# A change to a kernel

A Trainium2 kernel in raw Bass. Each change is traced through the code before it is run; then its result is given, and at the end why.

## The inputs

The reference program's inputs, by name, type and shape:

~~~text
x: float32 [4, 32, 32, 768]
L0_conv_Wqkv: float32 [768, 2304]
L0_conv_Wproj: float32 [768, 768]
L0_conv_bproj: float32 [768]
L0_conv_rel_pos_h: float32 [63, 64]
L0_conv_rel_pos_w: float32 [63, 64]
L1_conv_qkv_w: float32 [768, 2304]
L1_conv_qkv_b: float32 [2304]
L1_conv_proj_w: float32 [768, 768]
L1_conv_proj_b: float32 [768]
L1_conv_rel_pos_h: float32 [95, 64]
L1_conv_rel_pos_w: float32 [95, 64]
~~~

## The kernel

This version passes the check below. Parts that the changes do not touch are left out, as marked.

~~~python
from contextlib import ExitStack
import concourse.bass as bass
from concourse import mybir
F32 = mybir.dt.float32
F32R = mybir.dt.float32r
ALU = mybir.AluOpType
ACT = mybir.ActivationFunctionType
AX_X = mybir.AxisListType.X
P = 128
LAYERS, B, HW, C = 2, 4, 32, 768
S = HW * HW
HEADS, HD = 12, 64
PAIRS = HEADS // 2
CT = C // P
GROUPS = 32
HALF = 512
WC = 256
QKV_CHUNKS, PROJ_CHUNKS = 3 * C // WC, C // WC
CHUNKS = QKV_CHUNKS + PROJ_CHUNKS
SCALE = HD ** -0.5
EPS = 1e-5
STEPS = 8
AHEAD = 2
PROBS = 4
BA, BB, BH, BW = 4, 2, 8, 16
CHANNELS = slice(0, P, 2)
REL_W, REL_H = slice(1, P, 4), slice(3, P, 8)
MAX_ROW = 7
MAX_REL = [slice(1, P, 4), slice(3, P, 4)]
SET = 4
VH, VL = STEPS * (HD + 1), STEPS * HD
VHEAD = VH + VL
REL_BANKS = (0, 1, 2, 3, 6, 7)
ROWS = HW // 2
RECIPS = 2 * 16 * PAIRS
K_PLACE = (2, 2, 0, 1, 3, 2)
V_PLACE = (0, 1, 2, 3, 0, 3)
FIRST_MAX = {(3, 4): (0, 0), (3, 5): (0, 1), (4, 0): (0, 2), (5, 0): (0, 3), (4, 1): (0, 4), (5, 1): (0, 5), (4, 2): (0, 6),
             (5, 2): (0, 7), (5, 3): (1, 0), (4, 4): (1, 1), (4, 5): (1, 2), (5, 4): (1, 3)}
V_ORDER = [(d, k) for d in range(4) for k in range(CT)] + [(d, k) for k in range(4) for d in (4, 5)] + [
    (d, k) for d in (4, 5) for k in (4, 5)]
STAGED = [("q", m) for m in range(CT)] + [("k", 0), ("r", 0), ("r", 1), ("k", 1), ("r", 2), ("k", 2), ("r", 3), ("k", 3),
                                          ("r", 4), ("k", 4), ("r", 5), ("k", 5)]
NSTAGED = len(STAGED)
LATE = 3
ORDER = ["SSMABC"] * LATE + ["SSARBCM", "SSABMC"] + ["SSMABC"] * 3
def two_layers(nc, x, wqkv, wproj, qk_bias, v_bias, proj_bias, by_row, by_col, code_max, code_score, ident, member, member_t,
               result):
    with ExitStack() as ctx:
        def sb(name, shape, dt=F32):
            return ctx.enter_context(nc.sbuf_tensor(name, shape, dt))
        def sem(name):
            return ctx.enter_context(nc.semaphore(name))
        sums_dram = nc.dram_tensor("sums_scratch", (LAYERS * B, HEADS, S), F32, kind="Internal").ap()
        recips_dram = nc.dram_tensor("recips_scratch", (LAYERS * B, HEADS, S), F32, kind="Internal").ap()
        split_dram = {what: nc.dram_tensor(what + "_scratch", (PAIRS, P, 2, S), F32, kind="Internal").ap() for what in "qkr"}
        PART = {"q": (1, 0), "k": (0, 1), "r": (0, 1)}
        col_dram = nc.dram_tensor("col_scratch", (LAYERS, P, HW, P), F32, kind="Internal").ap()
        max_code_dram = nc.dram_tensor("max_code_scratch", (HD, S), F32, kind="Internal").ap()
        score_code_dram = nc.dram_tensor("score_code_scratch", (HD, S), F32, kind="Internal").ap()
        state = nc.dram_tensor("state_scratch", ((LAYERS + 1) * B, C, S), F32, kind="Internal").ap()
        R = sb("R", [P, 27 * S], F32R)
        def rtile(i, count=1):
            return R[:, i * S:(i + count) * S]
# ... lines 65 to 74 left out
        def wsplit(slot, low):
            o = (12 if slot else 15) * S + low * CT * WC
            return R[:, o:o + CT * WC].rearrange("p (k n) -> p k n", k=CT)
# ... lines 78 to 83 left out
        with nc.sbuf_tensor("images", [P, HEADS * VHEAD], F32) as images:
            pass
        V = sb("V", [P, HEADS * VHEAD], F32R)
        v_heads = V[:, :].rearrange("p (h r) -> p h r", h=HEADS)
        xT = images[:, 0:CT * S].rearrange("p (m s) -> p m s", m=CT)
# ... lines 89 to 91 left out
        def v_high(h):
            return V[:, h * VHEAD:h * VHEAD + VH].rearrange("p (t c) -> p t c", c=HD + 1)
        def v_low(h):
            return V[:, h * VHEAD + VH:(h + 1) * VHEAD].rearrange("p (t c) -> p t c", c=HD)
# ... lines 96 to 117 left out
        ps = ctx.enter_context(nc.psum_tensor("ps", [P, 8, HALF], F32))
        def D(i):
            return ps[:, 2 * i:2 * i + 2, :].rearrange("p a n -> p (a n)")
        own = [slice(0, HD), slice(HD, P)]
        consts = sem("consts")
# ... lines 123 to 125 left out
        x_loaded = sem("x_loaded")
        resid_loaded = sem("resid_loaded")
        y_done = sem("y_done")
        copied = sem("copied")
        codes_copied = sem("codes_copied")
        w_loaded = [sem("w_loaded0"), sem("w_loaded1")]
        primed = sem("primed")
        gate = sem("gate")
# ... lines 134 to 159 left out
        score_codes = [sem("score_codes0"), sem("score_codes1")]
# ... lines 161 to 173 left out
        pv_done = sem("pv_done")
# ... lines 175 to 188 left out
        def stage_at(what, m):
            z = STAGED.index((what, m))
            return z, [stage[z % 2][i] for i in PART[what]]
        def stage_free(engine, lb, z):
            engine.wait_ge(stage_stored[z % 2], 16 * (NSTAGED // 2 * lb + z // 2) + 16)
        def bias_out(op, r, on_act):
            at = 2 * (r % ROWS)
            bank = ps[:, REL_BANKS[r % len(REL_BANKS)], 0:2 * CT * HW]
            if r < ROWS:
                a, h = at // BH, at % BH
                out = bias_rows[0:2 * HW, :, :].rearrange("p m (a b n) -> p m a b n", a=BA, b=BB)[:, :, a, :, h * BW:(h + 2) * BW]
                in_ = bank[0:2 * HW].rearrange("p (m b n) -> p m b n", m=CT, b=BB)
            else:
                b, w = at // BW, at % BW
                out = bias_rows[2 * HW:P, :, :].rearrange("p m (a n) -> p (m a) n", a=BA)[:, :, b * BH * BW:(b + 1) * BH * BW]
                out = out.rearrange("p m (h w) -> p m h w", h=BH)[:, :, :, w:w + 2]
                in_ = bank[2 * HW:P].rearrange("p (i m h) -> p m h i", i=2, h=BH)
            return op(out, in_, ACT.Copy) if on_act else op(out, in_)
        @block.sync
        def _(sp):
            for j in range(CT):
                sp.dma_start(first_x[:, j, :], x[0, j * P:(j + 1) * P, :]).then_inc(first_loaded[j], 16)
            def load_chunk(n, layer, j):
                sp.wait_ge(ws_ready, CHUNKS * n + j + 1)
                sp.sem_inc(gate, 1)
                w, c0 = (wqkv, j * WC) if j < QKV_CHUNKS else (wproj, (j - QKV_CHUNKS) * WC)
                src = w[bass.ds(layer, 1), :, c0:c0 + WC].rearrange("a (k p) n -> p (a k) n", p=P)
                sp.dma_start(wraw[:, j % 2, :, :], src).then_inc(w_loaded[j % 2], 16)
            def store_split(lb, what, m):
                z = STAGED.index((what, m))
                sp.wait_ge(lo_staged, NSTAGED * lb + z + 1)
                sp.sem_inc(gate, 1)
                sp.dma_start(split_dram[what][m].rearrange("r l s -> r (l s)"),
                             rtile(23 + 2 * (z % 2), 2).bitcast(F32)).then_inc(stage_stored[z % 2], 16)
            def high_rows(what, p, first, count):
                return split_dram[what][bass.ds(p, 1), first:first + count, PART[what][0], :].rearrange("a r s -> r (a s)")
            def both_rows(what, p, first, count):
                return split_dram[what][bass.ds(p, 1), first:first + count].rearrange("a r l s -> (a r l) s")
            def load_max_ops(e, p):
                sp.dma_start(Qm[e][CHANNELS, :].bitcast(F32), high_rows("q", p, e * HD, HD)).then_inc(max_ops[e], 16)
                for kind in range(2):
                    sp.dma_start(Qm[e][MAX_REL[kind], :].bitcast(F32),
                                 high_rows("r", p, (2 * kind + e) * HW, HW)).then_inc(max_ops[e], 16)
                sp.dma_start(Km[e][CHANNELS, :].bitcast(F32), high_rows("k", p, e * HD, HD)).then_inc(max_ops[e], 16)
            def load_score_ops(e, p):
                sp.dma_start(K1[e][CHANNELS, :].bitcast(F32), high_rows("k", p, e * HD, HD)).then_inc(score_ops[e], 16)
                sp.dma_start(K2[e].bitcast(F32), both_rows("k", p, e * HD, HD)).then_inc(score_ops[e], 16)
                sp.dma_start(Q2[e].bitcast(F32), both_rows("q", p, e * HD, HD)).then_inc(score_ops[e], 16)
            def load_max_codes(e):
                sp.dma_start(Km[e][1:P:2, :].bitcast(F32), max_code_dram).then_inc(max_codes[e], 16)
            def load_score_codes(e):
                sp.dma_start(K1[e][1:P:2, :].bitcast(F32), score_code_dram).then_inc(score_codes[e], 16)
            def load_bias_rows(e, p, a, done):
                first = SET * e + 2 * (a % 2)
                rows = both_rows("r", p, e * HW + a * BH, BH).rearrange("r (a s) -> r a s", a=1)
                sp.dma_start(ring.bitcast(F32)[REL_H, first:first + 2, :], rows.to_broadcast([2 * BH, BB, S])).then_inc(done, 16)
            def load_set(e, p):
                dst = ring.bitcast(F32)[:, SET * e:SET * (e + 1), :]
                src = split_dram["q"][bass.ds(p, 1), e * HD:(e + 1) * HD, PART["q"][0], :].rearrange("a r s -> r a s")
                sp.dma_start(dst[CHANNELS], src.to_broadcast([HD, SET, S])).then_inc(set_loaded[e][0], 16)
                for i in range(2):
                    src = split_dram["r"][bass.ds(p, 1), (2 + e) * HW:(3 + e) * HW].rearrange("a (b r) l s -> (r l) (a b) s", b=BB)
                    sp.dma_start(dst[REL_W, 2 * i:2 * i + 2], src).then_inc(set_loaded[e][i], 16)
                    load_bias_rows(e, p, i, set_loaded[e][i])
            def next_bias_rows(e, p, n, a):
                sp.wait_ge(sc_done, STEPS * n + 2 * a - 2)
                sp.sem_inc(gate, 1)
                load_bias_rows(e, p, a, bias_loaded[e][a - 2])
            def head_rows(dram, lb, h):
                return dram[bass.ds(lb, 1), bass.ds(h, 1), :].rearrange("a h s -> (a h) s")
            def pair_rows(dram, lb, p):
                return dram[bass.ds(lb, 1), bass.ds(2 * p, 2)].rearrange("a h s -> (a h s)").rearrange("(p n) -> p n", p=P)
            def even_sums(lb, p, g):
                sp.wait_ge(out_taken, 4 * g + 4)
                sp.sem_inc(gate, 1)
                sp.dma_start(head_rows(sums_dram, lb, 2 * p),
                             attn[HD:HD + 1, bass.ds(p, 1), :].rearrange("p a s -> p (a s)")).then_inc(sum_stored[0], 16)
            def odd_sums(lb, p, g):
                sp.wait_ge(out_taken, 4 * g + 6)
                sp.sem_inc(gate, 1)
                sp.dma_start(head_rows(sums_dram, lb, 2 * p + 1), odd_out[HD:HD + 1, :]).then_inc(sum_stored[1], 16)
                sp.wait_ge(sum_stored[0], 16 * g + 32)
                sp.sem_inc(gate, 1)
                sp.dma_start(attn[HD:P, bass.ds(p, 1), :].rearrange("p a s -> p (a s)"), odd_out[0:HD, :]).then_inc(out_moved, 16)
            def load_sums(lb, p, g):
                sp.wait_ge(sum_stored[1], 16 * g + 32)
                sp.sem_inc(gate, 1)
                sp.dma_start(rs[:, :], pair_rows(sums_dram, lb, p)).then_inc(rs_loaded, 16)
            def store_recips(lb, p, g):
                sp.wait_ge(rs_ready, g + 1)
                sp.sem_inc(gate, 1)
                sp.dma_start(pair_rows(recips_dram, lb, p), rs[:, :]).then_inc(rs_stored, 16)
            def load_recips(lb, p, g):
                sp.wait_ge(rs_stored, 16 * g + 16)
                sp.sem_inc(gate, 1)
                sp.wait_ge(an_ready, g + 1)
                sp.sem_inc(gate, 1)
                for e in range(2):
                    sp.dma_start(recip[own[e], :], head_rows(recips_dram, lb, 2 * p + e).to_broadcast([HD, S])).then_inc(recip_loaded, 16)
            def pair(lb, p, first=False, max_ahead=True, last=False):
                g = PAIRS * lb + p
                n = 2 * g
                next_bias_rows(0, p, n, 2)
                if first:
                    sp.wait_ge(v_dead, CT * (lb + 1))
                    sp.sem_inc(gate, 1)
                    load_score_codes(1)
                load_score_ops(1, p)
                if not first:
                    odd_sums(lb, p - 1, g - 1)
                next_bias_rows(0, p, n, 3)
                if not first:
                    load_sums(lb, p - 1, g - 1)
                if not last:
                    sp.wait_ge(max_done, STEPS * (n + 2))
                    sp.sem_inc(gate, 1)
                    load_max_ops(1, p + 1)
                else:
                    sp.wait_ge(pv_done, STEPS * (HEADS * lb + 6) + PROBS)
                    sp.sem_inc(gate, 1)
                    sp.wait_ge(copied, 16 * (lb + 2))
                    sp.sem_inc(gate, 1)
                    sp.dma_start(xT[:, :, :], state[bass.ds(lb + 1, 1)].rearrange("a (m p) s -> p (a m) s", p=P)).then_inc(x_loaded, 16)
                if not first:
                    store_recips(lb, p - 1, g - 1)
                    load_recips(lb, p - 1, g - 1)
                if not last:
                    sp.wait_ge(sc_done, STEPS * (n + 1))
                    sp.sem_inc(gate, 1)
                    load_set(0, p + 1)
                next_bias_rows(1, p, n + 1, 2)
                if not last:
                    load_score_ops(0, p + 1)
                even_sums(lb, p, g)
                next_bias_rows(1, p, n + 1, 3)
                if max_ahead:
                    sp.wait_ge(max_done, STEPS * (n + 3))
                    sp.sem_inc(gate, 1)
                    load_max_ops(0, p + 2)
                if not last:
                    sp.wait_ge(sc_done, STEPS * (n + 2))
                    sp.sem_inc(gate, 1)
                    load_set(1, p + 1)
                else:
                    load_chunk(lb, lb // B, QKV_CHUNKS + 2)
            load_chunk(0, 0, 0)
            for dst, src in ((memb, member), (membt, member_t), (idt, ident)):
                sp.dma_start(dst[tuple([slice(None)] * len(dst.shape))], src).then_inc(consts, 16)
            load_chunk(0, 0, 1)
            sp.wait_ge(xs_ready, CT)
            sp.sem_inc(gate, 1)
            sp.dma_start(col_dram, by_col).then_inc(codes_copied, 16)
            sp.dma_start(max_code_dram, code_max).then_inc(codes_copied, 16)
            sp.dma_start(score_code_dram, code_score).then_inc(codes_copied, 16)
            sp.dma_start(state[0:1], x[0:1]).then_inc(copied, 16)
            sp.wait_ge(codes_copied, 48)
            sp.sem_inc(gate, 1)
            with sp.Fori(0, LAYERS * B) as lb:
                layer = lb // B
                sp.dma_start(qkb[:, :], qk_bias[bass.ds(layer, 1)].rearrange("a p m -> p (a m)")).then_inc(small, 16)
                sp.dma_start(vb[:, :], v_bias[bass.ds(layer, 1)].rearrange("a p m -> p (a m)")).then_inc(small, 16)
                sp.dma_start(projb[:, :], proj_bias[bass.ds(layer, 1)].rearrange("a p m -> p (a m)")).then_inc(small, 16)
                load_chunk(lb, layer, 2)
                sp.dma_start(row_table, by_row[bass.ds(layer, 1)].rearrange("a p r n -> p (a r) n")).then_inc(tables, 16)
                sp.dma_start(col_table, col_dram[bass.ds(layer, 1)].rearrange("a p r n -> p (a r) n")).then_inc(tables, 16)
                load_chunk(lb, layer, 3)
                for m in range(CT):
                    store_split(lb, "q", m)
                    if m % 2:
                        load_chunk(lb, layer, m // 2 + 4)
                store_split(lb, "k", 0)
                store_split(lb, "r", 0)
                store_split(lb, "r", 1)
                load_max_codes(0)
                load_score_codes(0)
                sp.wait_ge(stage_stored[0], 16 * (NSTAGED // 2 * lb + 4) + 16)
                sp.sem_inc(gate, 1)
                sp.wait_ge(stage_stored[1], 16 * (NSTAGED // 2 * lb + 4) + 16)
                sp.sem_inc(gate, 1)
                load_max_ops(0, 0)
                load_score_ops(0, 0)
                store_split(lb, "k", 1)
                load_chunk(lb, layer, 7)
                for m in range(2, CT):
                    store_split(lb, "r", m)
                    store_split(lb, "k", m)
                    if m == 3:
                        load_chunk(lb, layer, 8)
                load_chunk(lb, layer, 9)
                ahead = (lb + 1) % B
                sp.dma_start(state[bass.ds(ahead, 1)], x[bass.ds(ahead, 1)]).then_inc(copied, 16)
                sp.wait_ge(v_done, (CT - 1) * lb + 4)
                sp.sem_inc(gate, 1)
                load_max_codes(1)
                load_max_ops(1, 0)
                load_chunk(lb, layer, 10)
                sp.wait_ge(v_dead, CT * lb + 2)
                sp.sem_inc(gate, 1)
                load_set(0, 0)
                sp.wait_ge(max_done, STEPS * (HEADS * lb + 1))
                sp.sem_inc(gate, 1)
                load_max_ops(0, 1)
                for i in range(2):
                    sp.wait_ge(stage_stored[i], 16 * NSTAGED // 2 * (lb + 1) + 16)
                    sp.sem_inc(gate, 1)
                sp.wait_ge(v_dead, CT * lb + 4)
                sp.sem_inc(gate, 1)
                load_set(1, 0)
                pair(lb, 0, first=True)
                with sp.Fori(0, PAIRS - 3) as i:
                    pair(lb, i + 1)
                pair(lb, PAIRS - 2, max_ahead=False)
                pair(lb, PAIRS - 1, max_ahead=False, last=True)
                g = PAIRS * (lb + 1)
                odd_sums(lb, PAIRS - 1, g - 1)
                load_sums(lb, PAIRS - 1, g - 1)
                store_recips(lb, PAIRS - 1, g - 1)
                load_recips(lb, PAIRS - 1, g - 1)
                sp.wait_ge(pv_done, STEPS * HEADS * (lb + 1) + PROBS)
                sp.sem_inc(gate, 1)
                sp.dma_start(resid, state[bass.ds(lb, 1)].rearrange("a (m p) s -> p (a m) s", p=P)).then_inc(resid_loaded, 16)
                following = (lb + 1) % (LAYERS * B) // B
                load_chunk(lb + 1, following, 0)
                load_chunk(lb + 1, following, 1)
                for m in range(CT):
                    sp.wait_ge(y_evac, CT * (lb + 1) + m + 1)
                    sp.sem_inc(gate, 1)
                    for dst in (state[bass.ds(lb + B, 1), m * P:(m + 1) * P, :], result[bass.ds(lb, 1), m * P:(m + 1) * P, :]):
                        sp.dma_start(dst.rearrange("a p s -> p (a s)"), resid[:, m, :]).then_inc(stored, 16)
            sp.wait_ge(stored, 32 * CT * LAYERS * B + 16)
            sp.sem_inc(gate, 1)
        @block.tensor
        def _(pe):
            def three(out, a, b, first, last):
                pe.matmul(out, a[0], b[0], start=first, stop=False)
                pe.matmul(out, a[0], b[1], start=False, stop=False)
                return pe.matmul(out, a[1], b[0], start=False, stop=last)
            def weights_step(slot, m, k, dst):
                cols = slice(m * P, (m + 1) * P)
                for half in range(2):
                    toks = slice(half * HALF, (half + 1) * HALF)
                    last = three(dst[:, toks], (wsplit(slot, 0)[:, k, cols], wsplit(slot, 1)[:, k, cols]),
                                 (xh[k][:, toks], xl[k][:, toks]), k == 0, k == CT - 1)
                return last
            def token_group(slot, half, k, dst):
                for i in range(4):
                    toks = slice((4 * half + i) * P, (4 * half + i + 1) * P)
                    last = three(dst[:, i * WC:(i + 1) * WC], (xh[k][:, toks], xl[k][:, toks]),
                                 (wsplit(slot, 0)[:, k, :], wsplit(slot, 1)[:, k, :]),
                                 k == 0 and i % 2 == 0, k == CT - 1 and i % 2 == 1)
                return last
            def max_tile(e, g, n, j, spare=False, start=False):
                if j == 0:
                    pe.wait_ge(max_ops[e], 64 * (g + 1))
                if not (start and j < 2):
                    pe.wait_ge(max_taken, STEPS * n + j - (1 if spare else 0))
                if j == 0 and not start:
                    pe.wait_ge(row_ready, n)
                dst = D(1) if spare and j % 2 else D(2)
                for half in range(2):
                    ks = slice(half * HALF, (half + 1) * HALF)
                    last = pe.matmul(dst[:, ks], Qm[e][:, j * P:(j + 1) * P], Km[e][:, ks], start=True, stop=True)
                last.then_inc(max_done, 1)
            def max_row(n):
                pe.wait_ge(max_spread, n + 1)
                pe.matmul(ps[0:SET * STEPS, 4, 0:P], nmax_all[:, :, :].rearrange("p v t -> p (v t)"), idt[:, :],
                          start=True, stop=True).then_inc(row_done, 1)
            def scores(e, g, n, u, s, part, guarded=True):
                if part == 0:
                    if u == 0:
                        pe.wait_ge(score_ops[e], 48 * (g + 1))
                        pe.wait_ge(row_loaded[e], 16 * (g + 1 + e))
                    if u in (0, 2):
                        pe.wait_ge(set_loaded[e][u // 2], (48 - 8 * u) * (g + 1))
                    if u in (4, 6):
                        pe.wait_ge(bias_loaded[e][u // 2 - 2], 16 * (g + 1))
                    if guarded:
                        pe.wait_ge(probs_ready, 2 * s - 2)
                ks = slice(u * P, (u + 1) * P)
                for half in range(2):
                    qs = slice(half * HALF, (half + 1) * HALF)
                    out = D(u % 2)[:, qs]
                    if part == 0:
                        pe.matmul(out, K1[e][:, ks], ring[:, SET * e + u % 4, qs], start=True, stop=False)
                    else:
                        last = pe.matmul(out, K2[e][:, ks], Q2[e][:, qs], start=False, stop=True)
                if part == 1:
                    last.then_inc(sc_done, 1)
            def values(h, n, u, s, part):
                vh, vl = v_high(h), v_low(h)
                if part < 2:
                    if part == 0:
                        pe.wait_ge(probs_ready, 2 * (s + 1))
                    if u == 0:
                        pe.wait_ge(out_taken, 2 * n + part + 1)
                    qs = slice(part * HALF, (part + 1) * HALF)
                    pe.matmul(ps[0:HD + 1, 6 + part, :], vh[:, u, :], Ph[u % PROBS][:, qs], start=(u == 0), stop=False)
                    pe.matmul(ps[0:HD, 6 + part, :], vl[:, u, :], Ph[u % PROBS][:, qs], start=False, stop=False)
                else:
                    pe.wait_ge(lo_ready, s + 3)
                    for half in range(2):
                        qs = slice(half * HALF, (half + 1) * HALF)
                        last = pe.matmul(ps[0:HD + 1, 6 + half, :], vh[:, u, :], Pl[u % PROBS][:, qs], start=False, stop=(u == STEPS - 1))
                    last.then_inc(pv_done, 1)
            def pair(lb, p, last_pair):
                g = PAIRS * lb + p
                for t in range(2 * STEPS):
                    e, u = t // STEPS, t % STEPS
                    n, s = 2 * g + e, 2 * STEPS * g + t
                    f = (t + AHEAD) // STEPS
                    part = 0
                    for what in ORDER[u]:
                        if what in "ABC":
                            values(2 * p + e, n, u, s, "ABC".index(what))
                        elif what == "S":
                            if not (last_pair and f == 2):
                                scores(f % 2, g + f // 2, 2 * g + f, (t + AHEAD) % STEPS, s + AHEAD, part)
                                part += 1
                        elif what == "R":
                            if not (last_pair and e == 1):
                                max_row(n + 1)
                        else:
                            h = e + (1 if u < LATE else 2)
                            if not (last_pair and h > 1):
                                max_tile(h % 2, g + h // 2, 2 * g + h, (u - LATE) % STEPS)
            def group_sums(n, value):
                if value == 0:
                    pe.wait_ge(aggr_ready, CT * (n + 1))
                else:
                    pe.wait_ge(norm_dve, 7 * n + 5)
                for c in range(CT):
                    moving = cvar[:, c:c + 1] if value else mv[:, c, 0:1]
                    last = pe.matmul(ps[0:GROUPS, 6, value:value + 1], memb[:, c, :], moving, start=(c == 0), stop=(c == CT - 1))
                last.then_inc(norm_pe, 1)
            def group_spread(n, value):
                if value == 0:
                    pe.wait_ge(norm_dve, 7 * n + 1)
                else:
                    pe.wait_ge(norm_pool, n + 1)
                for c in range(CT):
                    last = pe.matmul(ps[:, 7, CT * value + c:CT * value + c + 1], membt[:, c, :], gstat[:, 2 * value:2 * value + 1], start=True, stop=True)
                last.then_inc(norm_pe, 1)
            pe.wait_ge(consts, 48)
            for value in range(2):
                group_sums(0, value)
                group_spread(0, value)
            with pe.Fori(0, LAYERS * B) as lb:
                def qk_tile(m, dst):
                    if m % 2 == 0:
                        pe.wait_ge(ws_ready, CHUNKS * lb + m // 2 + 3)
                    for k in range(CT):
                        if m == 0:
                            pe.wait_ge(xs_ready, CT * lb + k + 1)
                        last = weights_step(m // 2 % 2, m % 2, k, dst)
                    last.then_inc(mt_done, 1)
                def bias_free(r):
                    pe.wait_ge(rel_dve if r % 2 else rel_act, ROWS * lb + r // 2 + 1)
                def bias_tile(r):
                    bank = ps[:, REL_BANKS[r % len(REL_BANKS)], 0:2 * CT * HW]
                    for i in range(2):
                        at = 2 * (r % ROWS) + i
                        if r < ROWS:
                            moving = qT.rearrange("p m (a b h w) -> p m a b h w", a=BA, b=BB, h=BH)[:, :, at // BH, :, at % BH, :]
                            out = bank[0:2 * HW].rearrange("p (m b i w) -> p m b i w", m=CT, b=BB, i=2)[:, :, :, i, :]
                            table = row_table[:, at, :]
                        else:
                            moving = qTw.rearrange("p m (w h) -> p m w h", w=HW)[:, :, at, :]
                            out = bank[:, i * CT * HW:(i + 1) * CT * HW].rearrange("p (m h) -> p m h", m=CT)
# ... lines 557 to 583 left out
                qk_tile(CT + 5, D(K_PLACE[5]))
                n0 = HEADS * lb
                for d, k in V_ORDER:
                    j = CT + d // 2
                    if d % 2 == 0 and k == 0:
                        pe.wait_ge(ws_ready, CHUNKS * lb + j + 3)
                    if k == 0 and d < 4:
                        pe.wait_ge(lo_staged, NSTAGED * lb + STAGED.index(("k", (2, 3, 5, 4)[d])) + 1)
                    elif k == 0:
                        pe.wait_ge(v_evac, CT * lb + (1 if d == 4 else 4))
                    last = token_group(j % 2, d % 2, k, D(V_PLACE[d]))
                    if d == CT - 1:
                        last.then_inc(v_dead, 1)
                    elif k == CT - 1:
                        last.then_inc(v_done, 1)
                    if (d, k) in FIRST_MAX:
                        h, tile = FIRST_MAX[d, k]
                        if (h, tile) == (0, 0):
                            pe.wait_ge(max_codes[0], 16 * (lb + 1))
                            pe.wait_ge(v_evac, CT * lb + 3)
                        if (h, tile) == (1, 0):
                            pe.wait_ge(max_codes[1], 16 * (lb + 1))
                        max_tile(h, PAIRS * lb, n0 + h, tile, spare=True, start=(h == 0))
                    if (d, k) == (4, 3):
                        max_row(n0)
                pe.wait_ge(v_evac, CT * lb + 5)
                pe.wait_ge(score_codes[0], 16 * (lb + 1))
                for u in range(AHEAD):
                    if u == 1:
                        pe.wait_ge(max_taken, STEPS * (n0 + 1) + 4)
                    for part in range(2):
                        scores(0, PAIRS * lb, n0, u, None, part, guarded=False)
                max_tile(1, PAIRS * lb, n0 + 1, 4)
                pe.wait_ge(v_evac, CT * (lb + 1))
                pe.wait_ge(ones_ready, lb + 1)
                pe.wait_ge(score_codes[1], 16 * (lb + 1))
                pe.sem_inc(gate, 1)
                for p in range(PAIRS):
                    pair(lb, p, p == PAIRS - 1)
                pe.wait_ge(probs_ready, 2 * STEPS * HEADS * (lb + 1))
                def y_step(m, k):
                    last = weights_step((m // 2 + 1) % 2, m % 2, k, D(m % 3))
                    if m == CT - 1:
                        last.then_inc(y_dead, 1)
                    elif k == CT - 1:
                        last.then_inc(y_done, 1)
                for m in range(3):
                    if m % 2 == 0:
                        pe.wait_ge(ws_ready, CHUNKS * lb + QKV_CHUNKS + m // 2 + 3)
                    for k in range(CT - 1):
                        if m == 0:
                            pe.wait_ge(al_ready, CT * lb + k + 1)
                        if m == 2:
                            if k == 0:
                                pe.wait_ge(out_taken, 2 * HEADS * (lb + 1) + 2)
                            if k < 4:
                                (group_sums, group_spread)[k % 2](lb + 1, k // 2)
                        y_step(m, k)
                pe.wait_ge(al_ready, CT * (lb + 1))
                for m in range(3):
                    y_step(m, CT - 1)
                for m in range(3, CT):
                    if m % 2 == 0:
                        pe.wait_ge(ws_ready, CHUNKS * lb + QKV_CHUNKS + m // 2 + 3)
                    pe.wait_ge(y_evac, CT * (lb + 1) + m - 2)
                    for k in range(CT):
                        y_step(m, k)
        @block.scalar
        def _(act):
            def copy(out, in_):
                return act.activation(out, in_, ACT.Copy)
            def w_high(n, j):
                act.wait_ge(w_loaded[j % 2], 16 * (CHUNKS // 2 * n + j // 2 + 1))
                copy(wsplit(j % 2, 0), wraw[:, j % 2, :, :]).then_inc(wh_ready, 1)
            def exps(u, s):
                act.wait_ge(sc_done, s + 1)
                act.wait_ge(lo_ready, s + 1)
                act.activation(p32[:, u % 2, :], D(u % 2), ACT.Exp, scale=SCALE).then_inc(probs_ready, 1)
                act.wait_ge(pv_done, s + 1)
                act.activation(Ph[u % PROBS], D(u % 2), ACT.Exp, scale=SCALE).then_inc(probs_ready, 1)
            def load_row(e, n):
                act.wait_ge(row_ready, n + 1)
                act.dma_start(R[MAX_ROW:MAX_ROW + 1, SET * e * S:SET * (e + 1) * S].bitcast(F32),
                              rowf[:, :].bitcast(F32)).then_inc(row_loaded[e], 16)
            def out_half(e, p, g, half):
                cols = slice(half * HALF, (half + 1) * HALF)
                if e == 0:
                    dst = attn[0:HD + 1, bass.ds(p, 1), cols].rearrange("p a s -> p (a s)")
                else:
                    dst = odd_out[0:HD + 1, cols]
                    if half == 0:
                        act.wait_ge(sum_stored[1], 16 * g + 16)
                        act.wait_ge(out_moved, 16 * g + 16)
                copy(dst, ps[0:HD + 1, 6 + half, :]).then_inc(out_taken, 1)
            def attn_high(c):
                act.activation(xh[c], attn[:, c, :], ACT.Identity, bias=vb[:, c:c + 1]).then_inc(ah_ready, 1)
            def x_high(n, k, xT=xT):
                act.wait_ge(xn_ready, CT * n + k + 1)
                copy(xh[k], xT[:, k, :]).then_inc(xh_ready, 1)
            def key_high(lb, m):
                z, tiles = stage_at("k", m)
                stage_free(act, lb, z)
                act.wait_ge(mt_done, 2 * CT * lb + CT + m + 1)
                act.activation(tiles[0], D(K_PLACE[m]), ACT.Identity, bias=qkb[:, CT + m:CT + m + 1]).then_inc(hi_staged, 1)
            def bias_high(lb, m):
                z, tiles = stage_at("r", m)
                stage_free(act, lb, z)
                copy(tiles[0], bias_rows[:, m, :]).then_inc(hi_staged, 1)
            def value_high(lb, d):
                if d < CT - 1:
                    act.wait_ge(v_done, (CT - 1) * lb + d + 1)
                else:
                    act.wait_ge(v_dead, CT * (lb + 1))
                t0, h0 = d % 2 * 4, d // 2 * 4
                for_tiles = v_heads[:, h0:h0 + 4, 0:VH].rearrange("p h (t c) -> p t h c", c=HD + 1)[:, t0:t0 + 4, :, 0:HD]
                copy(for_tiles, D(V_PLACE[d]).rearrange("p (t h c) -> p t h c", t=4, h=4)).then_inc(vh_ready, 1)
            def pair(lb, p, last_pair):
                g = PAIRS * lb + p
                for t in range(2 * STEPS):
                    e, u = t // STEPS, t % STEPS
                    s = 2 * STEPS * g + t
                    if not (last_pair and t + AHEAD >= 2 * STEPS):
                        exps((t + AHEAD) % STEPS, s + AHEAD)
                    if u == LATE and not (last_pair and e == 1):
                        load_row(1 - e, 2 * g + e + 1)
                    if u == STEPS - 1:
                        act.wait_ge(pv_done, s + 1 + PROBS)
                        for half in range(2):
                            out_half(e, p, g, half)
                    if last_pair and t == 5:
                        act.wait_ge(max_done, STEPS * HEADS * (lb + 1))
                        w_high(lb, QKV_CHUNKS)
                    if last_pair and t in (8, 10, 12, 14):
                        c = t // 2 - 4
                        act.wait_ge(sc_done, 2 * STEPS * g + STEPS + (0, 0, 6, 8)[c])
                        act.wait_ge(an_ready, PAIRS * lb + c + 2)
                        attn_high(c)
                    if last_pair and t == 14:
                        act.wait_ge(sc_done, 2 * STEPS * (g + 1))
                        w_high(lb, QKV_CHUNKS + 1)
            w_high(0, 0)
            for k in range(CT):
                x_high(0, k, first_x)
            with act.Fori(0, LAYERS * B) as lb:
                act.wait_ge(y_dead, CT * lb + 1)
                w_high(lb, 1)
# ... lines 730 to 763 left out
                pair(lb, PAIRS - 1, True)
                act.wait_ge(pv_done, STEPS * HEADS * (lb + 1) + PROBS)
                act.wait_ge(an_ready, PAIRS * (lb + 1))
                attn_high(4)
# ... lines 768 to 777 left out
        def _(dve):
            for ring_sem, free in ((ws_ready, 2), (lo_ready, 2), (pv_done, PROBS), (out_taken, 2), (y_dead, 1), (y_evac, CT),
                                   (stored, 16), (sum_stored[0], 16), (sum_stored[1], 16), (out_moved, 16), (an_ready, 1),
                                   (stage_stored[0], 16), (stage_stored[1], 16), (row_loaded[1], 16)):
                dve.sem_inc(ring_sem, free)
            def max_take(e, n, j, spare=False):
                dve.wait_ge(max_done, STEPS * n + j + 1)
                dve.tensor_reduce(nmax[:, e, j:j + 1], D(1) if spare and j % 2 else D(2), AX_X, ALU.max, negate=True).then_inc(max_taken, 1)
            def max_all(e, n):
                dve.wait_ge(max_taken, STEPS * (n + 1))
                dve.tensor_copy(nmax_all[:, :, :], nmax[:, e:e + 1, :].to_broadcast([P, SET, STEPS])).then_inc(max_spread, 1)
            def row(e, g, n):
                dve.wait_ge(row_done, n + 1)
                dve.wait_ge(row_loaded[1 - e], 16 * (g + 1))
                dve.tensor_copy(rowf[:, :], ps[0:SET * STEPS, 4, 0:P]).then_inc(row_ready, 1)
            def low(u, s):
                dve.wait_ge(probs_ready, 2 * (s + 1))
                dve.wait_ge(pv_done, s + 1)
                dve.tensor_tensor(Pl[u % PROBS], p32[:, u % 2, :], Ph[u % PROBS], ALU.subtract).then_inc(lo_ready, 1)
            def normalise_pair(lb, p):
                g = PAIRS * lb + p
                dve.wait_ge(recip_loaded, 32 * (g + 1))
                dve.wait_ge(out_moved, 16 * (g + 1) + 16)
                tile = attn[:, bass.ds(p, 1), :].rearrange("p a s -> p (a s)")
                dve.tensor_tensor(tile, tile, recip[:, :], ALU.mult).then_inc(an_ready, 1)
            def attn_low(lb, c):
                dve.wait_ge(ah_ready, CT * lb + c + 1)
                dve.scalar_tensor_tensor(xl[c], attn[:, c, :], vb[:, c:c + 1], xh[c], ALU.add, ALU.subtract).then_inc(al_ready, 1)
            def recips(g):
                dve.wait_ge(rs_loaded, 16 * (g + 1))
                dve.reciprocal(rs[:, :], rs[:, :]).then_inc(rs_ready, 1)
            def pair(lb, p, last_pair, first_pair=False):
                g = PAIRS * lb + p
                for t in range(2 * STEPS):
                    e, u = t // STEPS, t % STEPS
                    n, s = 2 * g + e, 2 * STEPS * g + t
                    if u == LATE and not (last_pair and e == 1):
                        row(1 - e, g + e, n + 1)
                    h = e + (1 if u < LATE else 2)
                    if not (last_pair and h > 1):
                        max_take(h % 2, 2 * g + h, (u - LATE) % STEPS)
                        if u == LATE - 1:
                            max_all(h % 2, 2 * g + h)
                    if not (last_pair and t + AHEAD >= 2 * STEPS):
                        low((t + AHEAD) % STEPS, s + AHEAD)
                    if t == 3 and not first_pair:
                        recips(g - 1)
                    if t == 12 and not first_pair:
                        normalise_pair(lb, p - 1)
                    if last_pair and t in (8, 10, 12, 14):
                        attn_low(lb, t // 2 - 4)
            def x_stats(n, c, xT=xT):
                for half in range(2):
                    dve.bn_stats(stats[:, c, 6 * half:6 * half + 6], xT[:, c, half * HALF:(half + 1) * HALF]).then_inc(stat_ready, 1)
            def x_aggregate(n):
                dve.wait_ge(stat_ready, 2 * CT * (n + 1))
                dve.sem_inc(gate, 1)
                for c in range(CT):
                    dve.bn_aggr(mv[:, c, :], stats[:, c, :]).then_inc(aggr_ready, 1)
            def means_in(n):
                dve.wait_ge(norm_pe, 4 * n + 1)
                dve.tensor_copy(gstat[:, 0:1], ps[0:GROUPS, 6, 0:1]).then_inc(norm_dve, 1)
            def deviations(n):
                dve.wait_ge(norm_pe, 4 * n + 2)
                dve.tensor_copy(cmean[:, :], ps[:, 7, 0:CT]).then_inc(norm_dve, 1)
                dve.wait_ge(norm_dve, 7 * n + 2)
                dve.tensor_tensor(dev[:, :], mv[:, :, 0], cmean[:, :], ALU.subtract).then_inc(norm_dve, 1)
                dve.wait_ge(norm_dve, 7 * n + 3)
                dve.tensor_tensor(dev2[:, :], dev[:, :], dev[:, :], ALU.mult).then_inc(norm_dve, 1)
                dve.wait_ge(norm_dve, 7 * n + 4)
                dve.tensor_tensor(cvar[:, :], dev2[:, :], mv[:, :, 1], ALU.add).then_inc(norm_dve, 1)
            def variances_in(n):
                dve.wait_ge(norm_pe, 4 * n + 3)
                dve.tensor_scalar(gstat[:, 1:2], ps[0:GROUPS, 6, 1:2], EPS, None, ALU.add).then_inc(norm_dve, 1)
            def spread_in(n):
                dve.wait_ge(norm_pe, 4 * n + 4)
                dve.tensor_copy(crstd[:, :], ps[:, 7, CT:2 * CT]).then_inc(norm_dve, 1)
            def x_norm(n, c, xT=xT):
                if c == 0:
                    dve.wait_ge(norm_dve, 7 * (n + 1))
                dve.tensor_scalar(xT[:, c, :], xT[:, c, :], cmean[:, c:c + 1], crstd[:, c:c + 1],
                                  ALU.subtract, ALU.mult).then_inc(xn_ready, 1)
            def x_low(n, k, xT=xT):
                dve.wait_ge(xh_ready, CT * n + k + 1)
                dve.tensor_tensor(xl[k], xT[:, k, :], xh[k], ALU.subtract).then_inc(xs_ready, 1)
            def y_out(lb, m):
                if m < CT - 1:
                    dve.wait_ge(y_done, (CT - 1) * lb + m + 1)
                else:
                    dve.wait_ge(y_dead, CT * (lb + 1) + 1)
                dve.scalar_tensor_tensor(resid[:, m, :], D(m % 3), projb[:, m:m + 1], resid[:, m, :],
                                         ALU.add, ALU.add).then_inc(y_evac, 1)
            def query_split(lb, m):
                z, tiles = stage_at("q", m)
                dve.wait_ge(mt_evac, CT * lb + m + 1)
                if m == 0:
                    dve.wait_ge(stored, 32 * CT * lb + 16)
                stage_free(dve, lb, z)
                dve.tensor_copy(tiles[0], qT[:, m, :]).then_inc(qh_staged, 1)
                dve.wait_ge(qh_staged, CT * lb + m + 1)
                dve.tensor_tensor(tiles[1], qT[:, m, :], tiles[0], ALU.subtract).then_inc(lo_staged, 1)
                for b in range(BB):
                    src = qT[:, m, :].rearrange("p (a b n) -> p a b n", a=BA, b=BB)[:, :, b, :].rearrange("p a (h w) -> p a h w", h=BH)
                    dst = qTw[:, m, b * BW * HW:(b + 1) * BW * HW].rearrange("p (w a h) -> p a h w", a=BA, h=BH)
                    dve.tensor_copy(dst, src).then_inc(qw_ready, 1)
            def key_low(lb, m):
                z, tiles = stage_at("k", m)
                dve.wait_ge(hi_staged, 2 * CT * lb + z - CT + 1)
                dve.scalar_tensor_tensor(tiles[1], D(K_PLACE[m]), qkb[:, CT + m:CT + m + 1], tiles[0],
                                         ALU.add, ALU.subtract).then_inc(lo_staged, 1)
            def bias_low(lb, m):
                z, tiles = stage_at("r", m)
                dve.wait_ge(hi_staged, 2 * CT * lb + z - CT + 1)
                dve.tensor_tensor(tiles[1], bias_rows[:, m, :], tiles[0], ALU.subtract).then_inc(lo_staged, 1)
            def value_low(lb, d):
                dve.wait_ge(vh_ready, CT * lb + d + 1)
                t0, h0 = d % 2 * 4, d // 2 * 4
                high = v_heads[:, h0:h0 + 4, 0:VH].rearrange("p h (t c) -> p t h c", c=HD + 1)[:, t0:t0 + 4, :, 0:HD]
                dst = v_heads[:, h0:h0 + 4, VH:VHEAD].rearrange("p h (t c) -> p t h c", c=HD)[:, t0:t0 + 4]
                dve.tensor_tensor(dst, D(V_PLACE[d]).rearrange("p (t h c) -> p t h c", t=4, h=4), high,
                                  ALU.subtract).then_inc(v_evac, 1)
            dve.wait_ge(consts, 48)
            for c in range(CT):
                dve.wait_ge(first_loaded[c], 16)
                x_stats(0, c, first_x)
            x_aggregate(0)
            means_in(0)
            deviations(0)
            variances_in(0)
            spread_in(0)
            for c in range(CT):
                x_norm(0, c, first_x)
            for k in range(CT):
                x_low(0, k, first_x)
            with dve.Fori(0, LAYERS * B) as lb:
                dve.wait_ge(small, 48 * (lb + 1))
                for m in range(CT):
                    query_split(lb, m)
                key_low(lb, 0)
                for r in range(1, HW, 2):
                    dve.wait_ge(rel_done, HW * lb + r + 1)
                    bias_out(dve.tensor_copy, r, False).then_inc(rel_dve, 1)
                bias_low(lb, 0)
                bias_low(lb, 1)
                key_low(lb, 1)
                for m in range(2, CT):
                    bias_low(lb, m)
                    key_low(lb, m)
                n0 = HEADS * lb
                for d in range(3):
                    value_low(lb, d)
# ... lines 929 to 940 left out
                max_take(1, n0 + 1, 4)
                low(0, STEPS * HEADS * lb)
                low(1, STEPS * HEADS * lb + 1)
                pair(lb, 0, False, first_pair=True)
                with dve.Fori(0, PAIRS - 2) as i:
# ... lines 946 to 948 left out
                attn_low(lb, 4)
                dve.wait_ge(x_loaded, 16 * n)
                x_stats(n, 0)
                recips(PAIRS * lb + PAIRS - 1)
# ... lines 953 to 972 left out
        def _(pool):
            pool.memset(gstat[:, 3:4], -0.5).then_inc(primed, 1)
            pool.wait_ge(primed, 1)
            def w_low(lb, j):
                pool.wait_ge(wh_ready, CHUNKS * lb + j + 1)
                pool.tensor_tensor(wsplit(j % 2, 1), wraw[:, j % 2, :, :], wsplit(j % 2, 0), ALU.subtract).then_inc(ws_ready, 1)
            def inverse_deviation(n):
                pool.wait_ge(norm_dve, 7 * n + 6)
                pool.tensor_tensor(gstat[:, 2:3], gstat[:, 1:2], gstat[:, 3:4], ALU.pow).then_inc(norm_pool, 1)
                pool.wait_ge(norm_pool, n + 1)
                pool.sem_inc(gate, 1)
            w_low(0, 0)
            inverse_deviation(0)
            with pool.Fori(0, LAYERS * B) as lb:
                for j in range(1, 7):
                    w_low(lb, j)
                pool.wait_ge(rel_done, HW * (lb + 1))
                pool.wait_ge(lo_staged, NSTAGED * lb + CT)
                pool.sem_inc(gate, 1)
                ones = v_heads[:, :, 0:VH].bitcast(F32).rearrange("p h (t c) -> p h t c", c=HD + 1)[:, :, :, HD:HD + 1]
                pool.memset(ones.rearrange("p h t c -> p h (t c)"), 1.0).then_inc(ones_ready, 1)
                for j in range(7, QKV_CHUNKS + 2):
                    w_low(lb, j)
                inverse_deviation(lb + 1)
                for j in range(QKV_CHUNKS + 2, CHUNKS):
                    w_low(lb, j)
                w_low(lb + 1, 0)
def kernel(x, L0_conv_Wqkv, L0_conv_Wproj, L0_conv_bproj, L0_conv_rel_pos_h, L0_conv_rel_pos_w,
# ... lines 1001 to 1004 left out
    def f(a):
        return np.asarray(a)
    at = np.arange(HW)
    window = at[:, None] - at[None, :] + HW - 1
    by_row = np.zeros((LAYERS, P, HW, 2 * HW), np.float32)
    by_col = np.zeros((LAYERS, P, HW, P), np.float32)
    for l, (rh, rw) in enumerate(((L0_conv_rel_pos_h, L0_conv_rel_pos_w), (L1_conv_rel_pos_h, L1_conv_rel_pos_w))):
        for e in range(2):
# ... lines 1013 to 1043 left out
    ins = [nc.dram_tensor(f"in_{k}", a.shape, mybir.dt.from_np(a.dtype), kind="ExternalInput").ap() for k, a in arrays.items()]
    out = nc.dram_tensor("result", (LAYERS * B, C, S), F32, kind="ExternalOutput").ap()
# ... lines 1046 to 1050 left out
~~~

## The check

Each version is built for the chip and then run in the instruction-level simulator with its race detector on. The run must end, and the outputs must be finite and agree with the reference within bounds. A version can fail by a data race, a semaphore race, a deadlock, NaN or inf, wrong values, a read of memory that it has not written, or a refusal by the build. The simulator fills memory that was never written with NaN and refuses most reads of bytes that still belong to an earlier tile.

## Change 1, to the kernel above

~~~diff
--- before.py
+++ after.py
@@ -303,12 +303,6 @@
                     sp.wait_ge(max_done, STEPS * (n + 2))
                     sp.sem_inc(gate, 1)
                     load_max_ops(1, p + 1)
-                else:
-                    sp.wait_ge(pv_done, STEPS * (HEADS * lb + 6) + PROBS)
-                    sp.sem_inc(gate, 1)
-                    sp.wait_ge(copied, 16 * (lb + 2))
-                    sp.sem_inc(gate, 1)
-                    sp.dma_start(xT[:, :, :], state[bass.ds(lb + 1, 1)].rearrange("a (m p) s -> p (a m) s", p=P)).then_inc(x_loaded, 16)
                 if not first:
                     store_recips(lb, p - 1, g - 1)
                     load_recips(lb, p - 1, g - 1)
@@ -330,11 +324,17 @@
                     sp.sem_inc(gate, 1)
                     load_set(1, p + 1)
                 else:
+                    sp.wait_ge(pv_done, STEPS * (HEADS * lb + 6) + PROBS)
+                    sp.sem_inc(gate, 1)
+                    sp.wait_ge(copied, 16 * (lb + 2))
+                    sp.sem_inc(gate, 1)
+                    sp.dma_start(xT[:, :, :], state[bass.ds(lb + 1, 1)].rearrange("a (m p) s -> p (a m) s", p=P)).then_inc(x_loaded, 16)
                     load_chunk(lb, lb // B, QKV_CHUNKS + 2)
             load_chunk(0, 0, 0)
             for dst, src in ((memb, member), (membt, member_t), (idt, ident)):
                 sp.dma_start(dst[tuple([slice(None)] * len(dst.shape))], src).then_inc(consts, 16)
             load_chunk(0, 0, 1)
+            load_chunk(0, 0, 2)
             sp.wait_ge(xs_ready, CT)
             sp.sem_inc(gate, 1)
             sp.dma_start(col_dram, by_col).then_inc(codes_copied, 16)
@@ -348,7 +348,6 @@
                 sp.dma_start(qkb[:, :], qk_bias[bass.ds(layer, 1)].rearrange("a p m -> p (a m)")).then_inc(small, 16)
                 sp.dma_start(vb[:, :], v_bias[bass.ds(layer, 1)].rearrange("a p m -> p (a m)")).then_inc(small, 16)
                 sp.dma_start(projb[:, :], proj_bias[bass.ds(layer, 1)].rearrange("a p m -> p (a m)")).then_inc(small, 16)
-                load_chunk(lb, layer, 2)
                 sp.dma_start(row_table, by_row[bass.ds(layer, 1)].rearrange("a p r n -> p (a r) n")).then_inc(tables, 16)
                 sp.dma_start(col_table, col_dram[bass.ds(layer, 1)].rearrange("a p r n -> p (a r) n")).then_inc(tables, 16)
                 load_chunk(lb, layer, 3)
@@ -415,6 +414,7 @@
                     sp.sem_inc(gate, 1)
                     for dst in (state[bass.ds(lb + B, 1), m * P:(m + 1) * P, :], result[bass.ds(lb, 1), m * P:(m + 1) * P, :]):
                         sp.dma_start(dst.rearrange("a p s -> p (a s)"), resid[:, m, :]).then_inc(stored, 16)
+                load_chunk(lb + 1, following, 2)
             sp.wait_ge(stored, 32 * CT * LAYERS * B + 16)
             sp.sem_inc(gate, 1)
         @block.tensor
@@ -502,6 +502,8 @@
                             values(2 * p + e, n, u, s, "ABC".index(what))
                         elif what == "S":
                             if not (last_pair and f == 2):
+                                if p == 0 and t + AHEAD == STEPS and part == 0:
+                                    pe.wait_ge(score_codes[1], 16 * (lb + 1))
                                 scores(f % 2, g + f // 2, 2 * g + f, (t + AHEAD) % STEPS, s + AHEAD, part)
                                 part += 1
                         elif what == "R":
@@ -616,7 +618,6 @@
                 max_tile(1, PAIRS * lb, n0 + 1, 4)
                 pe.wait_ge(v_evac, CT * (lb + 1))
                 pe.wait_ge(ones_ready, lb + 1)
-                pe.wait_ge(score_codes[1], 16 * (lb + 1))
                 pe.sem_inc(gate, 1)
                 for p in range(PAIRS):
                     pair(lb, p, p == PAIRS - 1)
@@ -896,7 +897,6 @@
                 dst = v_heads[:, h0:h0 + 4, VH:VHEAD].rearrange("p h (t c) -> p t h c", c=HD)[:, t0:t0 + 4]
                 dve.tensor_tensor(dst, D(V_PLACE[d]).rearrange("p (t h c) -> p t h c", t=4, h=4), high,
                                   ALU.subtract).then_inc(v_evac, 1)
-            dve.wait_ge(consts, 48)
             for c in range(CT):
                 dve.wait_ge(first_loaded[c], 16)
                 x_stats(0, c, first_x)
~~~

### Trace

1. The hunks, in order.
 - SP `pair`: the `last` branch with the `pv_done` and `copied` waits and the `xT` load (`x_loaded`) is removed from before `store_recips`.
 - The same block is added in the final `else`, before `load_chunk(lb, lb // B, QKV_CHUNKS + 2)`.
 - SP prologue: `load_chunk(0, 0, 2)` is added (`wraw` slot 0, `w_loaded[0]`).
 - SP body head: `load_chunk(lb, layer, 2)` is removed.
 - SP body tail: `load_chunk(lb + 1, following, 2)` is added.
 - PE: the `score_codes[1]` wait moves from before the pairs to the first odd-head score.
 - DVE: the prologue's `wait_ge(consts, 48)` is removed.

2. The `xT` load. It writes columns 0 to 6143 of `images`, the bytes of `V`. VHEAD is 520 + 512 = 1032, so six heads cover 6192 columns, that is, heads 0 to 5. `pv_done` of 8*(12 lb + 6) + 4, with PROBS = 4 primed, means that 12 lb + 6 heads have finished. The guard moved with the load. Heads 6 to 11 lie above column 6192. No overlap arises.

3. Can the later place deadlock? DVE meets `dve.wait_ge(x_loaded, 16 * n)` after its last pair and after `attn_low(lb, 4)`. Before the load, SP now also passes `store_recips`/`load_recips` for pair 4, `next_bias_rows(1, ..)`, which at a = 3 needs sc_done 8(n+1)+4, and `even_sums`. Their producers are `recips(g - 1)` at t = 3, `normalise_pair` of earlier pairs, ACT's `out_half` for the even head, and PE scores inside the last pair. All precede the DVE wait. `recips` of the last pair follows `x_stats(n, 0)`, but its `load_sums` lies after the load on SP. No cycle.

4. The source `state[lb+1]`. The `copied` wait of 16*(lb+2) counts one prologue copy and lb+1 body copies, and it moved too. For lb+1 >= 4 the row comes from stores of body lb-3; DVE's `stored` wait of 32*CT*lb+16 in this body already covers those, and SP later waits on DVE results. The later issue keeps that chain.

5. Prologue chunk 2. `load_chunk` waits ws_ready >= 3: DVE primes 2, and `w_low(0, 0)` adds 1. That instruction needs ACT's `w_high(0, 0)`, then chunk 0 landed; neither needs anything behind SP's new wait. Slot 0 is overwritten only after both its readers finish. Is the value ambiguous? Pool can add 1 only after chunk 0 was loaded, which itself needs DVE's 2, so no.

6. Tail chunk 2. For lb = 0 the wait is 12 + 3 = 15 = 2 + 13, the thirteenth being `w_low(lb + 1, 0)`, the last of Pool's body. It needs chunk 0 of the next body, loaded earlier in this tail, and ACT's `w_high(lb+1, 0)`, whose line is among those left out; the old code demanded the same count before the next body's chunk 2, with only three small loads between. For lb = 7 the wait is 99, and DVE's 2 with Pool's 1 + 96 gives 99. It is met. The layer is `following`: for lb = 3, 4 % 8 // 4 = 1, equal to the next body's `layer`; for lb = 7 it is 0, in bounds.

7. `w_loaded[0]` counts: per body chunks 0, 2, 4, 6, 8, 10 in order, 16 each; body 0 takes chunk 2 from the prologue, later bodies from the tail, so each is loaded once. Chunk 2 is issued only after chunk 0 landed, so no two loads fill one count. The unused load at the end resembles chunk 1's, on a different slot, and hits no reader.

8. Did removing the head load strip an order from `row_table`? The wait of 12 lb + 3 still stands before it on SP, in prologue or tail. `qkb`, `vb` and `projb` now come after it, thus later than before.

9. `score_codes[1]`. K1[1] is first read by `scores(1, ...)` with u = 0: p = 0, t + 2 = 8, so t = 6, part 0. The added wait sits exactly there. At t = 0 to 5 the scores use K1[0]; max tiles use Qm/Km under `max_ops`; values stay under `v_evac` and `ones_ready`, whose `gate` remains. SP's load needs sc_done 8n+2 and `v_dead`, both given before the pairs. Closed.

10. `consts`. DVE's printed instructions read none of `memb`, `membt` or `idt`; PE reads them after its own `wait_ge(consts, 48)`. DVE's first read, `first_x`, waits `first_loaded[c]`.

11. No fault was found. The riskiest new access is the tail's overwrite of `wraw` slot 0, closed by `sp.wait_ge(ws_ready, CHUNKS * n + j + 1)`. A pass is forecast, with the unseen ACT tail and `wraw` layout as residue.

Verdict before the run: it passes the check (chance of passing: 90 in 100).

### Result

The version failed with a semaphore race.

~~~text
SemaphoreRace: The program ends on core 0 but no engine of the core is ordered after these semaphore increments. Wait for each on core 0 before the program ends (a plain Pool drain also waits for Pool's own DMAs):
  semaphore $114 w_loaded0: SP (I-1029) (incremented it to 800)
~~~

## Trying a fix

The message says that no engine is ordered after SP's increment of `w_loaded0` to 800 when the program ends. Each body loads six even chunks, so eight bodies give 8 * 6 * 16 = 768. The chunk 0 load for body 8 makes 784, which the wait of `w_high(lb + 1, 0)` would count. The added `load_chunk(lb + 1, following, 2)` then makes 800 at lb = 7. No ninth body runs, so its usual wait in `w_high` for chunk 2 never comes. Step 7 took this unused load as harmless because nothing reads its data, but its completion still needs a wait. SP must therefore wait for 16 * 50 before ending. Placing that wait after `Fori` keeps both the early loads and the loop intact. The other slot's spare load is not named.

~~~diff
--- before.py
+++ after.py
@@ -416,4 +416,6 @@
                         sp.dma_start(dst.rearrange("a p s -> p (a s)"), resid[:, m, :]).then_inc(stored, 16)
                 load_chunk(lb + 1, following, 2)
+            sp.wait_ge(w_loaded[0], 16 * (CHUNKS // 2 * LAYERS * B + 2))
+            sp.sem_inc(gate, 1)
             sp.wait_ge(stored, 32 * CT * LAYERS * B + 16)
             sp.sem_inc(gate, 1)
~~~

The new wait evaluates to 16 * (6 * 8 + 2) = 800, exactly the final count, so SP is ordered after the named increment. The load is already issued once its `ws_ready` wait of 99 is met, and nothing in the other engines' code depends on SP after the loop, so no deadlock arises. The remaining risk is a second fault hidden by the end check, perhaps in left-out lines; the moved waits and loads otherwise trace clean, so a pass is likely. Chance of passing: 93 in 100.

The patched version passed the check.

The pass confirms that one wait for the final count closes the race, though it was not run on a chip. It cures the fault and keeps every moved load. SP now waits at the end for a load nobody reads. "SP must therefore wait" is too strong: the message accepts any engine of the core. That `w_high(lb + 1, 0)` counts chunk 0 of body 8 rests on left-out ACT lines. No hunk was tested alone.

## Why change 1 failed

The rule is the checker's: some engine of the core must be ordered after every DMA's semaphore increment before the program ends. SP's closing wait on `stored` says nothing of this load. Before the change chunk 2 was loaded at the body's head, so it was issued only on trips whose own chunk 2 was then used. Whether a late landing would harm a chip is unclear; the chunk feeds no result.

The trace in hindsight. Step 7 went wrong: "The unused load at the end resembles chunk 1's, on a different slot, and hits no reader." It found the load without a reader and treated that as harmless. It counted loads per body but neither the final value nor a wait that reaches it. The likeness to chunk 1 was assumed.

The printed code showed the need. SP closes the stores with `sp.wait_ge(stored, 32 * CT * LAYERS * B + 16)` and a `gate` increment. Step 6 worked out that SP's wait of 99 is met at lb = 7, which shows that the load is issued, and checked its bounds, but not its completion.

Of the deciding steps, 2 holds in its columns and 5 in its count; the 15 and 99 of step 6 are reached provided that the left-out ACT line `w_high(lb+1, 0)` is as the step supposes. The pass of the patched version agrees with them.

To carry over. When a prefetch is moved from a loop's head to the tail of the trip before, count its semaphore's final value and find a wait that orders some engine after that increment, because the last trip issues a load that no body consumes.
